# A change to a kernel

A Trainium2 kernel in raw Bass. Each change is traced through the code before it is run; then its result is given, and at the end why.

## The inputs

The reference program's inputs, by name, type and shape:

~~~text
x: float32 [16, 512, 512]
ctx_1024: float32 [16, 512, 512]
g_xattn: float32 [1]
g_ffn: float32 [1]
L0_ffn_w1: float32 [2048, 512]
L0_ffn_b1: float32 [2048]
L0_ffn_w2: float32 [512, 2048]
L0_ffn_b2: float32 [512]
~~~

## The kernel

This version passes the check below. Parts that the changes do not touch are left out, as marked.

~~~python
from contextlib import ExitStack
import concourse.bass as bass
from concourse import mybir
ALU = mybir.AluOpType
ACT = mybir.ActivationFunctionType
F32 = mybir.dt.float32
F32R = mybir.dt.float32r
F16 = mybir.dt.float16
F8 = mybir.dt.float8e4
P = 128
HEADS = 16
LOCAL = 128
NEG = -1e9
EPS = 1e-5
SLOTS = 64
BLK = 4
DC = 4
GRP = 4
JOBS = 2 * GRP
BIG = 3.0e38
ROWS = 3 * (512 // HEADS)
ST_LAG = 10
PV_LAG = 16
FFN_AT = 10
STACK_SLOTS = {1: 7, 2: 23, 3: 39, 0: 55}
OUT_SLOTS = {0: 31, 1: 47, 2: 63, 3: 15}
RSTD2_SLOT = 18
NORM_SLOTS = {0: 32, 1: 48, 2: 0, 3: 16}
XT_SLOTS = {0: 19, 1: 20, 2: 21, 3: 23}
NORM2_SLOTS = {0: 18, 1: 19, 2: 20, 3: 21}
STATS1_SLOTS = {0: 42, 1: 43, 2: 47, 3: 49}
Q_SLOTS = {0: 45, 1: 46, 2: 50, 3: 51}
Q_HI_SLOTS = {0: 47, 1: 48, 2: 51, 3: 52}
Q_LO_SLOTS = {0: 49, 1: 50, 2: 52, 3: 53}
K_SLOTS = {0: 47, 1: 48, 2: 49, 3: 50}
def window(qb):
    lo, hi = max(0, qb - 1), min(BLK - 1, qb + 1)
    return lo, hi - lo + 1, (lo - qb + 1) * P
def bank_jobs():
    jobs = []
    for g, slots in STACK_SLOTS.items():
        for j in range(JOBS):
            jobs.append((slots + j, 1, "stack", 1 if g == 0 else 0, g * JOBS + j))
    for g, n in OUT_SLOTS.items():
        jobs.append((n, 1, "out", -1 if g == 3 else 0, g))
    for tb in (0, 2):
        jobs.append((XT_SLOTS[tb], 1, "xt", -1, tb))
    for u in range(SLOTS // GRP):
        n = GRP * u + GRP + 1
        jobs.append((n % SLOTS, 0, "nmax", -(n // SLOTS), u))
    return sorted(jobs)
def flamingo_block(nc, x, ctx_in, g_xattn, g_ffn, w1, b1, w2, b2, out):
    NB, N, D = x.shape
    F = w1.shape[0]
    FT = F // P
    DH = D // HEADS
    SCALE = float(DH) ** -0.5
    assert N == BLK * P and D == DC * P and HEADS * BLK == SLOTS and FT * 3 + 16 == SLOTS
    def exists(s, rel):
        return 0 <= s + rel < NB
    with ExitStack() as stack:
        def sb(name, shape, dt):
            return stack.enter_context(nc.sbuf_tensor(name, shape, dt))
        def sem(name):
            return stack.enter_context(nc.semaphore(name))
        ctx_sb = [sb(f"ctx_sb{i}", [P, BLK, D], F32) for i in range(2)]
        x1 = [sb(f"x1_{i}", [P, BLK, D], F32) for i in range(2)]
        xr = sb("xr", [P, 2, D], F32)
        norm = sb("norm", [P, 2, D], F32)
        q_split = sb("q_split", [P, BLK, HEADS, 3, DH], F16)
        k_split = sb("k_split", [P, BLK, HEADS, 3, DH], F16)
        q_stack = sb("q_stack", [P, 2, GRP, N], F16)
        k_stack = sb("k_stack", [P, 2, GRP, N], F16)
        w1_hi = sb("w1_hi", [P, DC, F], F32R)
        w1_lo = sb("w1_lo", [P, DC, F], F32R)
        w2_q = sb("w2_q", [P, FT, D], F8)
# ... lines 77 to 83 left out
        attn = sb("attn", [P, BLK, P], F32)
# ... lines 85 to 88 left out
        ident16 = sb("ident16", [P, P], F16)
# ... lines 90 to 94 left out
        sums = sb("sums", [P, BLK, HEADS], F32)
        rsum = sb("rsum", [P, BLK, GRP], F32)
        stats1 = sb("stats1", [P, BLK, 6], F32)
        aggr1 = sb("aggr1", [P, BLK, 2], F32)
# ... lines 99 to 105 left out
        s_bank = [stack.enter_context(nc.psum_tensor(f"s_bank{i}", [P, 512], F32)) for i in range(2)]
        t_bank = [stack.enter_context(nc.psum_tensor(f"t_bank{i}", [P, 512], F32)) for i in range(2)]
        f_bank = [stack.enter_context(nc.psum_tensor(f"f_bank{i}", [P, 512], F32)) for i in range(2)]
        o_bank = stack.enter_context(nc.psum_tensor("o_bank", [P, 512], F32))
        m_bank = stack.enter_context(nc.psum_tensor("m_bank", [P, 512], F32))
        consts_ready = sem("consts_ready")
        picks_ready = sem("picks_ready")
# ... lines 113 to 119 left out
        ctx_landed = sem("ctx_landed")
        x1_landed = [sem(f"x1_landed{i}") for i in range(BLK)]
        xr_landed = [sem(f"xr_landed{i}") for i in range(2)]
        stored = [sem(f"stored{i}") for i in range(2)]
        scores_done = sem("scores_done")
        nmaxT_done = sem("nmaxT_done")
        st_done = sem("st_done")
        pv_done = sem("pv_done")
        stack_done = sem("stack_done")
        outT_done = sem("outT_done")
# ... lines 130 to 134 left out
        nmax_rows = sem("nmax_rows")
        stacked = sem("stacked")
        out_copied = sem("out_copied")
        rsum_done = sem("rsum_done")
        attn_done = sem("attn_done")
        x1_done = sem("x1_done")
        stats1_done, aggr1_done, veps1_done = sem("stats1_done"), sem("aggr1_done"), sem("veps1_done")
# ... lines 142 to 148 left out
        exp_done = sem("exp_done")
# ... lines 150 to 158 left out
        jobs = bank_jobs()
        w_pieces = FT + D // P * (F // 512)
        assert w_pieces == SLOTS // 2
        x_rows = x.rearrange("b (t p) d -> b t p d", p=P)
# ... lines 163 to 166 left out
        def shifted(n, lag):
            return (0, n - lag) if n >= lag else (-1, n - lag + SLOTS)
        def pairs():
            found = []
            for u in range(BLK * HEADS // GRP):
                kb = u % BLK
                lo, width, _ = window(kb)
                if kb > 0:
                    found.append((u, 0, True))
                if kb < BLK - 1:
                    found.append((u, (width - 1) * P, False))
            return found
        selects = pairs()
        def last_select(u):
            return sum(1 for v, _, _ in selects if v <= u)
        def xt_bank(tb):
            return m_bank if tb % 2 == 0 else f_bank[tb // 2 ^ 1]
        def pipeline(eng, body):
            for it in range(-1, 4):
                body(it, it)
            with eng.Fori(4, NB - 2, 2) as i:
                body(4, i)
                body(5, i + 1)
            for it in range(NB - 2, NB + 2):
                body(it, it)
        block = stack.enter_context(nc.Block())
        @block.sync
        def _(sp):
            for i, src in enumerate((g_xattn, g_ffn)):
                sp.dma_start(gates[:, i:i + 1], src.rearrange("(a n) -> a n", a=1).broadcast_to([P, 1])).then_inc(small_in, 16)
            sp.dma_start(b1_sb[:], b1.rearrange("(t p) -> p t", p=P), allow_slow_non_contiguous=True).then_inc(small_in, 16)
            sp.dma_start(norm[:, 1, :], b2.rearrange("(a n) -> a n", a=1).broadcast_to([P, D])).then_inc(small_in, 16)
            def body(s, e):
                if exists(s, 1):
                    if exists(s, -1):
                        sp.wait_ge(pv_done, e * 16)
                        sp.wait_ge(k_hi_done, (e + 1) * BLK)
                    sp.dma_start(ctx_sb[(s + 1) % 2][:], ctx_rows[e + 1]).then_inc(ctx_landed, 16)
                for tb in range(BLK):
                    if exists(s, -2):
                        sp.wait_ge(y_done, (e - 2) * BLK + tb + 1)
                        sp.dma_start(out_rows[e - 2, tb], y[:, tb % 2, :]).then_inc(stored[tb % 2], 16)
                    if exists(s, 0):
                        sp.dma_start(x1[s % 2][:, tb, :], x_rows[e, tb]).then_inc(x1_landed[tb], 16)
                if exists(s, 1):
                    for tb in range(BLK):
                        if tb >= 2:
                            sp.wait_ge(q_done, (e + 1) * BLK + tb - 1)
                        elif exists(s, 0):
                            sp.wait_ge(q_done, e * BLK + tb + 3)
                        sp.dma_start(xr[:, tb % 2, :], x_rows[e + 1, tb]).then_inc(xr_landed[tb % 2], 16)
            pipeline(nc.sync, body)
            for q in stored:
                sp.wait_ge(q, 16 * 2 * NB)
        @block.gpsimd
        def _(pool):
            nc.gpsimd.memset(ident[:], 0.0).then_inc(consts_ready, 1)
            nc.gpsimd.memset(ident16[:], 0.0).then_inc(consts_ready, 1)
            nc.gpsimd.memset(mask[:], 0.0).then_inc(consts_ready, 1)
            nc.gpsimd.memset(mhalf[:], -0.5).then_inc(consts_ready, 1)
            pool.wait_ge(consts_ready, 4)
            for t in (ident, ident16):
                nc.gpsimd.affine_select(out=t[:], in_=t[:], compare_op=ALU.not_equal, fill=1.0, base=0,
                                        pattern=[[-1, P]], channel_multiplier=1).then_inc(consts_ready, 1)
            nc.gpsimd.affine_select(out=mask[:], in_=mask[:], compare_op=ALU.is_ge, fill=NEG / SCALE, base=0,
                                    pattern=[[1, 3 * P]], channel_multiplier=-1).then_inc(consts_ready, 1)
            pool.wait_ge(consts_ready, 7)
            nc.gpsimd.affine_select(out=mask[:], in_=mask[:], compare_op=ALU.is_ge, fill=NEG / SCALE, base=2 * LOCAL,
                                    pattern=[[-1, 3 * P]], channel_multiplier=1).then_inc(consts_ready, 1)
            nc.gpsimd.memset(nmax[:], 0.0).then_inc(picks_ready, 1)
            pool.wait_ge(consts_ready, 8)
            pool.wait_ge(picks_ready, 1)
            nc.gpsimd.memset(k_stack[ROWS:P], 0.0).then_inc(picks_ready, 1)
            pool.wait_ge(picks_ready, 2)
            for part in range(2):
                for buf in range(2):
                    nc.gpsimd.affine_select(out=k_stack[ROWS:P, buf], in_=k_stack[ROWS:P, buf],
                                            compare_op=ALU.not_equal, fill=1.0, base=-GRP * part,
                                            pattern=[[-1, GRP], [0, N]], channel_multiplier=1).then_inc(picks_ready, 1)
                pool.wait_ge(picks_ready, 4 + 2 * part)
            def body(s, e):
                for n in range(SLOTS):
                    r, m = shifted(n, ST_LAG + GRP)
                    if m % GRP == 0 and exists(s, r):
                        u = m // GRP
                        pool.wait_ge(expt_done, (e + r) * SLOTS + m + GRP)
                        pool.sem_inc(waited["pool"], 1)
                        for v, col, before in selects:
                            if v == u:
                                block = probs_t[:, u % 2, :, col:col + P]
                                nc.gpsimd.affine_select(out=block, in_=block, compare_op=ALU.is_ge, fill=0.0, base=0,
                                                        pattern=[[0, GRP], [1 if before else -1, P]],
                                                        channel_multiplier=-1 if before else 1).then_inc(sel_done, 1)
                    if n == RSTD2_SLOT and exists(s, -1):
                        pool.wait_ge(veps2_done, e)
                        nc.gpsimd.tensor_tensor(rstd2[:], veps2[:], mhalf[:], ALU.pow).then_inc(rstd2_done, 1)
                    if exists(s, 1):
                        for tb in range(BLK):
                            if n == STATS1_SLOTS[tb]:
                                pool.wait_ge(veps1_done, (e + 1) * BLK + tb + 1)
                                nc.gpsimd.tensor_tensor(rstd1[:, tb:tb + 1], veps1[:, tb:tb + 1], mhalf[:, tb:tb + 1],
                                                        ALU.pow).then_inc(rstd1_done, 1)
                            if n == K_SLOTS[tb]:
                                pool.wait_ge(k_hi_done, (e + 1) * BLK + tb + 1)
                                nc.gpsimd.tensor_tensor(k_split[:, tb, :, 2, :],
                                                        ctx_sb[(s + 1) % 2][:, tb, :].rearrange("p (h d) -> p h d", h=HEADS),
                                                        k_split[:, tb, :, 0, :], ALU.subtract).then_inc(k_lo_done, 1)
            pipeline(nc.gpsimd, body)
        @block.scalar
        def _(act):
            def load_weights(k):
                t, c = divmod(k - FT, F // 512)
                src = w1_rows[k] if k < FT else w2_rows[t, c]
                act.dma_start(y[:, k % 2, :], src).then_inc(w_in[k % 2], 16)
# ... lines 281 to 284 left out
            def body(s, e):
                for n in range(SLOTS):
                    if exists(s, -1) and n - 1 in XT_SLOTS.values():
                        tb = [k for k in XT_SLOTS if XT_SLOTS[k] == n - 1][0]
                        act.wait_ge(xT_done, (e - 1) * BLK + tb + 1)
                        if tb == 0 and exists(s, -2):
                            act.wait_ge(ffn1_done, (e - 1) * FT)
                        nc.scalar.activation(xt_hi[:, :, tb * P:(tb + 1) * P],
                                             xt_bank(tb)[:].rearrange("p (c t) -> p c t", c=DC),
                                             ACT.Copy).then_inc(xt_hi_done, 1)
                    r, m = shifted(n, FFN_AT + 3)
                    if m >= 16 and (m - 16) % 3 == 0 and exists(s, r - 1):
                        f = (m - 16) // 3
                        act.wait_ge(ffn1_done, (e + r - 1) * FT + f + 1)
                        act.sem_inc(waited["act"], 1)
                        nc.scalar.activation(hq[:, f, :], f_bank[f % 2][:], ACT.Relu, bias=b1_sb[:, f:f + 1],
                                             saturate=False).then_inc(hq_done, 1)
                    r, m = shifted(n, ST_LAG + 1)
                    if exists(s, r):
                        u, width = m // GRP, window(m // GRP % BLK)[1]
                        act.wait_ge(st_done, (e + r) * SLOTS + m + 1)
                        if u >= 2 and m % GRP == 0:
                            act.wait_ge(pv_done, (e + r) * 16 + u - 1)
                        elif m % GRP == 0 and exists(s, r - 1):
                            act.wait_ge(pv_done, (e + r - 1) * 16 + 15 + u)
                        nc.scalar.activation(probs_t[:, u % 2, m % GRP, 0:width * P], t_bank[m % 2][:, 0:width * P],
                                             ACT.Exp, scale=SCALE).then_inc(expt_done, 1)
                    if exists(s, 0):
                        g, qb, h = n // 16, n // GRP % BLK, n // 16 * GRP + n % GRP
                        width = window(qb)[1]
                        act.wait_ge(max_done, e * SLOTS + n + 1)
                        scaled = masked[:, n % 2, 0:width * P]
                        nc.scalar.activation(scaled, scaled, ACT.Exp, bias=nbias[:, n:n + 1], scale=-1.0,
                                             accum_out=sums[:, qb, h:h + 1]).then_inc(exp_done, 1)
                    if exists(s, 1) and n in K_SLOTS.values():
                        tb = [k for k in K_SLOTS if K_SLOTS[k] == n][0]
                        if tb == 0:
                            act.wait_ge(ctx_landed, (e + 2) * 16)
                            if exists(s, 0):
                                act.wait_ge(stack_done, (e + 1) * BLK * JOBS)
                        nc.scalar.activation(k_split[:, tb, :, 0, :],
                                             ctx_sb[(s + 1) % 2][:, tb, :].rearrange("p (h d) -> p h d", h=HEADS),
                                             ACT.Copy).then_inc(k_hi_done, 1)
                    if exists(s, 1) and n in Q_HI_SLOTS.values():
                        tb = [k for k in Q_HI_SLOTS if Q_HI_SLOTS[k] == n][0]
                        act.wait_ge(q_done, (e + 1) * BLK + tb + 1)
                        nc.scalar.activation(q_split[:, tb, :, 0, :],
                                             norm[:, tb % 2, :].rearrange("p (h d) -> p h d", h=HEADS), ACT.Copy).then_inc(q_hi_done, 1)
                    if s == 0 and n % 2 == 1:
                        k = n // 2
                        act.wait_ge(w_t, k + 1)
                        if k + 2 < w_pieces:
                            load_weights(k + 2)
                        src = f_bank[k % 2][:].rearrange("p (c t) -> p c t", c=4)
                        if k < FT:
                            nc.scalar.activation(w1_hi[:, :, k * P:(k + 1) * P], src, ACT.Copy).then_inc(w_hi, 1)
                        else:
                            t, c = (k - FT) // (F // 512), (k - FT) % (F // 512)
                            nc.scalar.activation(w2_q[:, 4 * c:4 * c + 4, t * P:(t + 1) * P], src, ACT.Copy,
                                                 saturate=False).then_inc(w_hi, 1)
            pipeline(nc.scalar, body)
        @block.vector
        def _(dve):
            dve.wait_ge(small_in, 64)
            nc.vector.tensor_copy(b2_q[:], norm[:, 1, :]).then_inc(b2_ready, 1)
            def body(s, e):
                for n in range(SLOTS):
                    for slot, _, kind, rel, idx in jobs:
                        if kind == "stack" and slot == n - 1 and exists(s, rel):
                            g, j = idx // JOBS, idx % JOBS
                            dve.wait_ge(stack_done, (e + rel) * BLK * JOBS + idx + 1)
                            dst = (q_stack, k_stack)[j % 2]
                            nc.vector.tensor_copy(dst[0:ROWS, g % 2, j // 2, :], m_bank[0:ROWS, :].bitcast(F16)[:, 0:N]
                                                  ).then_inc(stacked, 1)
                    if exists(s, 0):
                        qb = n // GRP % BLK
                        _, width, col = window(qb)
                        dve.wait_ge(scores_done, e * SLOTS + n + 1)
                        if n >= 2 or exists(s, -1):
                            dve.wait_ge(exp_done, e * SLOTS + n - 1)
                        if n == 0 and s == 0:
                            dve.wait_ge(consts_ready, 8)
                        dve.sem_inc(waited["dve"], 1)
                        nc.vector.tensor_tensor_reduce(masked[:, n % 2, 0:width * P], s_bank[n % 2][:, 0:width * P],
                                                       mask[:, col:col + width * P], -SCALE, BIG, ALU.add, ALU.min,
                                                       accum_out=nbias[:, n:n + 1]).then_inc(max_done, 1)
                    if n % GRP == GRP - 1 and exists(s, 0):
                        u = n // GRP
                        dve.wait_ge(max_done, e * SLOTS + n + 1)
                        if u == 0 and s == 0:
                            dve.wait_ge(picks_ready, 6)
                        if u >= 2 or exists(s, -1):
                            dve.wait_ge(nmaxT_done, e * 16 + u - 1)
                        unit = nbias[:, n - GRP + 1:n + 1]
                        high, low = nmax[:, u % 2, 0:GRP], nmax[:, u % 2, GRP:2 * GRP]
                        nc.vector.tensor_scalar(high, unit, 1 / SCALE, None, ALU.mult).then_inc(nmax_hi_done, 1)
                        dve.wait_ge(nmax_hi_done, e * 16 + u + 1)
                        nc.vector.scalar_tensor_tensor(out=low, in0=unit, scalar=1 / SCALE, in1=high, op0=ALU.mult,
                                                       op1=ALU.subtract).then_inc(nmax_done, 1)
                    r, m = shifted(n, GRP + 1)
                    if m % GRP == 0 and exists(s, r):
                        u, g, qb = m // GRP, m // 16, m // GRP % BLK
                        dve.wait_ge(nmaxT_done, (e + r) * 16 + u + 1)
                        nc.vector.tensor_copy(
                            q_stack[ROWS:P, g % 2, :, qb * P:(qb + 1) * P],
                            m_bank[ROWS:P, :].bitcast(F16)[:, 0:P].unsqueeze(1).broadcast_to([P - ROWS, GRP, P])
                        ).then_inc(nmax_rows, 1)
                    r, m = shifted(n, PV_LAG + 1)
                    if m % 16 == 12 and exists(s, r):
                        g = m // 16
                        dve.wait_ge(pv_done, (e + r) * 16 + 4 * g + 4)
                        if g > 0 or exists(s, r - 1):
                            dve.wait_ge(outT_done, (e + r) * BLK + g)
                        nc.vector.tensor_copy(out_t[:], o_bank[:]).then_inc(out_copied, 1)
                    for g, slot in NORM_SLOTS.items():
                        r = -1 if g >= 2 else 0
                        if slot == n and exists(s, r):
                            dve.wait_ge(exp_done, (e + r) * SLOTS + 16 * (g + 1))
                            nc.vector.reciprocal(rsum[:], sums[:, :, g * GRP:(g + 1) * GRP]).then_inc(rsum_done, 1)
                            dve.wait_ge(rsum_done, (e + r) * BLK + g + 1)
                            dve.wait_ge(outT_done, (e + r) * BLK + g + 1)
                            nc.vector.tensor_tensor(attn[:].rearrange("p t (h d) -> p t h d", h=GRP),
                                                    m_bank[:].rearrange("p (t h d) -> p t h d", t=BLK, h=GRP),
                                                    rsum[:].unsqueeze(3).broadcast_to([P, BLK, GRP, DH]),
                                                    ALU.mult).then_inc(attn_done, 1)
                            dve.wait_ge(attn_done, (e + r) * BLK + g + 1)
                            if g == 0:
                                for q in x1_landed:
                                    dve.wait_ge(q, (e + r + 1) * 16)
                                dve.wait_ge(gates_ready, 1)
                            cols = x1[(s + r) % 2][:, :, g * P:(g + 1) * P]
                            nc.vector.scalar_tensor_tensor(out=cols, in0=attn[:], scalar=tg[:, 0:1], in1=cols,
                                                           op0=ALU.mult, op1=ALU.add).then_inc(x1_done, 1)
                    if exists(s, -1):
                        if n in (16, 17):
                            for tb in (2 * (n - 16), 2 * (n - 16) + 1):
                                dve.wait_ge(x1_done, e * BLK)
                                nc.vector.bn_stats(stats2[:, tb, :], x1[(s - 1) % 2][:, tb, :]).then_inc(stats2_done, 1)
                        if n == 17:
                            for tb in range(BLK):
                                dve.wait_ge(stats2_done, (e - 1) * BLK + tb + 1)
                                dve.sem_inc(waited["dve"], 1)
                                nc.vector.bn_aggr(aggr2[:, tb, :], stats2[:, tb, :]).then_inc(aggr2_done, 1)
                            dve.wait_ge(aggr2_done, e * BLK)
                            nc.vector.tensor_scalar(veps2[:], aggr2[:, :, 1], EPS, None, ALU.add
                                                    ).then_inc(veps2_done, 1)
                        if n in NORM2_SLOTS.values():
# ... lines 432 to 436 left out
                            nc.vector.tensor_scalar(norm[:, tb % 2, :], x1[(s - 1) % 2][:, tb, :], aggr2[:, tb, 0:1],
                                                    rstd2[:, tb:tb + 1], ALU.subtract, ALU.mult).then_inc(norm2_done, 1)
                        if n - 1 in XT_SLOTS.values():
                            tb = [k for k in XT_SLOTS if XT_SLOTS[k] == n - 1][0]
# ... lines 441 to 461 left out
                    if exists(s, 1):
                        for tb in range(BLK):
                            if n == STATS1_SLOTS[tb]:
                                dve.wait_ge(xr_landed[tb % 2], (e + 1) * 32 + 16 * (tb // 2) + 16)
                                nc.vector.bn_stats(stats1[:, tb, :], xr[:, tb % 2, :]).then_inc(stats1_done, 1)
                                dve.wait_ge(stats1_done, (e + 1) * BLK + tb + 1)
                                dve.sem_inc(waited["dve"], 1)
                                nc.vector.bn_aggr(aggr1[:, tb, :], stats1[:, tb, :]).then_inc(aggr1_done, 1)
                                dve.wait_ge(aggr1_done, (e + 1) * BLK + tb + 1)
                                nc.vector.tensor_scalar(veps1[:, tb:tb + 1], aggr1[:, tb, 1:2], EPS, None, ALU.add
# ... lines 472 to 476 left out
                            if n == Q_LO_SLOTS[tb]:
                                dve.wait_ge(q_hi_done, (e + 1) * BLK + tb + 1)
                                nc.vector.tensor_tensor(q_split[:, tb, :, 1, :],
                                                        norm[:, tb % 2, :].rearrange("p (h d) -> p h d", h=HEADS),
                                                        q_split[:, tb, :, 0, :], ALU.subtract).then_inc(q_lo_done, 1)
                                nc.vector.tensor_copy(q_split[:, tb, :, 2, :], q_split[:, tb, :, 0, :]
                                                      ).then_inc(q_dup_done, 1)
                            if n == Q_SLOTS[tb]:
                                dve.wait_ge(rstd1_done, (e + 1) * BLK + tb + 1)
                                if tb >= 2:
                                    dve.wait_ge(q_lo_done, (e + 1) * BLK + tb - 1)
                                nc.vector.tensor_scalar(norm[:, tb % 2, :], xr[:, tb % 2, :], aggr1[:, tb, 0:1],
                                                        rstd1[:, tb:tb + 1], ALU.subtract, ALU.mult).then_inc(q_done, 1)
                    if s == 0 and n % 2 == 1 and n // 2 < FT:
                        k = n // 2
                        dve.wait_ge(w_hi, k + 1)
                        cols = (slice(None), slice(None), slice(k * P, (k + 1) * P))
                        nc.vector.tensor_tensor(w1_lo[cols], f_bank[k % 2][:].rearrange("p (c t) -> p c t", c=4),
# ... lines 495 to 497 left out
        def _(pe):
            pe.wait_ge(consts_ready, 8)
            def wait_bank(s, e, at):
                for back in range(1, 3 * len(jobs)):
                    shift, k = divmod(at - back, len(jobs))
                    _, _, kind, rel, idx = jobs[k]
                    if exists(s + shift, rel):
                        b = e + shift + rel
                        if kind == "stack":
                            pe.wait_ge(stacked, b * BLK * JOBS + idx + 1)
                        elif kind == "out":
                            pe.wait_ge(attn_done, b * BLK + idx + 1)
                        elif kind == "nmax":
                            pe.wait_ge(nmax_rows, b * 16 + idx + 1)
                        else:
                            pe.wait_ge(xt_lo_done, b * BLK + idx + 1)
                        return
            def transpose_norm(bank, b, tb):
                pe.wait_ge(norm2_done, b * BLK + tb + 1)
                for c in range(DC):
                    last = nc.tensor.transpose(bank[:, c * P:(c + 1) * P], norm[:, tb % 2, c * P:(c + 1) * P], ident[:])
                last.then_inc(xT_done, 1)
            def bank_job(s, e, at):
                _, _, kind, rel, idx = jobs[at]
                wait_bank(s, e, at)
                b = e + rel
                if kind == "stack":
                    g, j = idx // JOBS, idx % JOBS
                    h = g * GRP + j // 2
                    if idx == 0:
                        pe.wait_ge(q_lo_done, (b + 1) * BLK)
                        pe.wait_ge(q_dup_done, (b + 1) * BLK)
                        pe.wait_ge(k_dup_done, (b + 1) * BLK)
                        pe.wait_ge(k_lo_done, (b + 1) * BLK)
                    src = (q_split, k_split)[j % 2]
                    for tb in range(BLK):
                        last = nc.tensor.transpose(m_bank[0:ROWS, :].bitcast(F16)[:, tb * P:(tb + 1) * P],
                                                   src[:, tb, h, :, :].rearrange("p a d -> p (a d)"), ident16[:])
                    last.then_inc(stack_done, 1)
                elif kind == "out":
                    pe.wait_ge(out_copied, b * BLK + idx + 1)
                    for tb in range(BLK):
                        last = nc.tensor.transpose(m_bank[:, tb * P:(tb + 1) * P], out_t[:, tb * P:(tb + 1) * P],
                                                   ident[:])
                    last.then_inc(outT_done, 1)
                elif kind == "nmax":
                    pe.wait_ge(nmax_done, b * 16 + idx + 1)
                    nc.tensor.transpose(m_bank[ROWS:P, :].bitcast(F16)[:, 0:P], nmax[:, idx % 2, :],
                                        ident16[:]).then_inc(nmaxT_done, 1)
                else:
                    transpose_norm(xt_bank(idx), b, idx)
            def ffn(s, e, n, half):
                back, n = shifted(n, FFN_AT)
                s, e = s + back, e + back
                if n < 16:
                    if exists(s, -2):
                        tb, b = n // 4, e - 2
                        for k in range(2 * half, 2 * half + 2):
                            f = n % 4 * 4 + k
                            if tb == 0:
                                if f == 0:
                                    pe.wait_ge(hq_done, b * FT + FT - 1)
                                if f == 12:
                                    pe.wait_ge(hq_done, (b + 1) * FT)
                            elif f == 0:
                                if tb == 1:
                                    pe.wait_ge(hq_done, (b + 1) * FT)
                                elif tb == 2 or not exists(s, -1):
                                    pe.wait_ge(y16_done, b * BLK + tb - 1)
                                else:
                                    pe.wait_ge(xt_lo_done, (b + 1) * BLK + 2)
                            if f == 0 or (f == 12 and tb == 0):
                                pe.sem_inc(waited["pe"], 1)
                            last = nc.tensor.matmul(f_bank[tb % 2][:], hq[:, f, tb * P:(tb + 1) * P], w2_q[:, f, :],
                                                    start=(f == 0), stop=(f == FT - 1))
                        if f == FT - 1:
                            last.then_inc(ffn2_done, 1)
                elif exists(s, -1):
                    f, b = (n - 16) // 3, e - 1
                    for k in range(2 * half, 2 * half + 2):
                        i = (n - 16) % 3 * 4 + k
                        if i == 0:
                            if f == 0:
                                pe.wait_ge(xt_lo_done, (b + 1) * BLK)
                                if s == 1:
                                    pe.wait_ge(w_hi, w_pieces)
                                    pe.wait_ge(w_lo, FT)
                            if f >= 2:
                                pe.wait_ge(hq_done, b * FT + f - 1)
                            elif exists(s, -2):
                                pe.wait_ge(y16_done, (b - 1) * BLK + f + 3)
                        w, xt = ((w1_hi, xt_hi), (w1_hi, xt_lo), (w1_lo, xt_hi))[i // DC]
                        last = nc.tensor.matmul(f_bank[f % 2][:], w[:, i % DC, f * P:(f + 1) * P], xt[:, i % DC, :],
                                                start=(i == 0), stop=(i == 11))
                    if i == 11:
                        last.then_inc(ffn1_done, 1)
            def body(s, e):
                for n in range(SLOTS):
                    if exists(s, 0):
                        g, qb, h4 = n // 16, n // GRP % BLK, n % GRP
                        lo, width, _ = window(qb)
                        if n % 16 == 0:
                            pe.wait_ge(stacked, e * BLK * JOBS + (g + 1) * JOBS)
                        if n >= 2 or exists(s, -1):
                            pe.wait_ge(max_done, e * SLOTS + n - 1)
                        nc.tensor.matmul(s_bank[n % 2][:, 0:width * P], q_stack[0:ROWS, g % 2, h4, qb * P:(qb + 1) * P],
                                         k_stack[0:ROWS, g % 2, h4, lo * P:(lo + width) * P],
                                         start=True, stop=True).then_inc(scores_done, 1)
                    ffn(s, e, n, 0)
                    for at, (slot, end, _, rel, _) in enumerate(jobs):
                        if slot == n and not end and exists(s, rel):
                            bank_job(s, e, at)
                    r, m = shifted(n, ST_LAG)
                    if exists(s, r):
                        g, kb, h4 = m // 16, m // GRP % BLK, m % GRP
                        lo, width, _ = window(kb)
                        if h4 == 0:
                            pe.wait_ge(nmax_rows, (e + r) * 16 + g * BLK + min(kb + 2, BLK))
                        if m >= 2 or exists(s, r - 1):
                            pe.wait_ge(expt_done, (e + r) * SLOTS + m - 1)
                        nc.tensor.matmul(t_bank[m % 2][:, 0:width * P], k_stack[:, g % 2, h4, kb * P:(kb + 1) * P],
                                         q_stack[:, g % 2, h4, lo * P:(lo + width) * P],
                                         start=True, stop=True).then_inc(st_done, 1)
                    ffn(s, e, n, 1)
                    r, m = shifted(n, PV_LAG)
                    if m % GRP == 0 and exists(s, r):
# ... lines 624 to 628 left out
                        for first, count in ([(0, width)] if kb in (0, BLK - 1) else [(0, 2), (2, 1)]):
                            for h4 in range(GRP):
                                h = u // BLK * GRP + h4
                                last = nc.tensor.matmul(
# ... lines 633 to 635 left out
                                    start=(kb == 0), stop=(kb == BLK - 1))
                        last.then_inc(pv_done, 1)
                    for at, (slot, end, _, rel, _) in enumerate(jobs):
                        if slot == n and end and exists(s, rel):
# ... lines 640 to 656 left out
_INS = ["x", "ctx_1024", "g_xattn", "g_ffn", "L0_ffn_w1", "L0_ffn_b1", "L0_ffn_w2", "L0_ffn_b2"]
def kernel(**inputs):
# ... lines 659 to 664 left out
    for name in _INS:
        a = _np.ascontiguousarray(inputs[name])
        arrays[f"in_{name}"] = a
        args.append(nc.dram_tensor(f"in_{name}", a.shape, _mybir.dt.from_np(a.dtype), kind="ExternalInput").ap())
    shape = inputs["x"].shape
    args.append(nc.dram_tensor("out_y", shape, _mybir.dt.float32, kind="ExternalOutput").ap())
# ... lines 671 to 674 left out
~~~

## The check

Each version is built for the chip and then run in the instruction-level simulator with its race detector on. The run must end, and the outputs must be finite and agree with the reference within bounds. A version can fail by a data race, a semaphore race, a deadlock, NaN or inf, wrong values, a read of memory that it has not written, or a refusal by the build. The simulator fills memory that was never written with NaN and refuses most reads of bytes that still belong to an earlier tile.

## Change 1, to the kernel above

~~~diff
--- before.py
+++ after.py
@@ -16,7 +16,6 @@
 BLK = 4
 DC = 4
 GRP = 4
-JOBS = 2 * GRP
 BIG = 3.0e38
 ROWS = 3 * (512 // HEADS)
 ST_LAG = 10
@@ -39,8 +38,8 @@
 def bank_jobs():
     jobs = []
     for g, slots in STACK_SLOTS.items():
-        for j in range(JOBS):
-            jobs.append((slots + j, 1, "stack", 1 if g == 0 else 0, g * JOBS + j))
+        for h4 in range(GRP):
+            jobs.append((slots + 2 * h4, 1, "stack", 1 if g == 0 else 0, g * GRP + h4))
     for g, n in OUT_SLOTS.items():
         jobs.append((n, 1, "out", -1 if g == 3 else 0, g))
     for tb in (0, 2):
@@ -69,8 +68,7 @@
         norm = sb("norm", [P, 2, D], F32)
         q_split = sb("q_split", [P, BLK, HEADS, 3, DH], F16)
         k_split = sb("k_split", [P, BLK, HEADS, 3, DH], F16)
-        q_stack = sb("q_stack", [P, 2, GRP, N], F16)
-        k_stack = sb("k_stack", [P, 2, GRP, N], F16)
+        stacks = sb("stacks", [P, 2, GRP, 2, N], F16)
         w1_hi = sb("w1_hi", [P, DC, F], F32R)
         w1_lo = sb("w1_lo", [P, DC, F], F32R)
         w2_q = sb("w2_q", [P, FT, D], F8)
@@ -197,6 +195,9 @@
             sp.dma_start(b1_sb[:], b1.rearrange("(t p) -> p t", p=P), allow_slow_non_contiguous=True).then_inc(small_in, 16)
             sp.dma_start(norm[:, 1, :], b2.rearrange("(a n) -> a n", a=1).broadcast_to([P, D])).then_inc(small_in, 16)
             def body(s, e):
+                if s == -1:
+                    for tb in range(BLK):
+                        sp.dma_start(x1[0][:, tb, :], x_rows[0, tb]).then_inc(x1_landed[tb], 16)
                 if exists(s, 1):
                     if exists(s, -1):
                         sp.wait_ge(pv_done, e * 16)
@@ -206,13 +207,13 @@
                     if exists(s, -2):
                         sp.wait_ge(y_done, (e - 2) * BLK + tb + 1)
                         sp.dma_start(out_rows[e - 2, tb], y[:, tb % 2, :]).then_inc(stored[tb % 2], 16)
-                    if exists(s, 0):
+                    if exists(s, 0) and s > 0:
                         sp.dma_start(x1[s % 2][:, tb, :], x_rows[e, tb]).then_inc(x1_landed[tb], 16)
-                if exists(s, 1):
+                if exists(s, 1) and s >= 0:
                     for tb in range(BLK):
                         if tb >= 2:
                             sp.wait_ge(q_done, (e + 1) * BLK + tb - 1)
-                        elif exists(s, 0):
+                        elif s > 0:
                             sp.wait_ge(q_done, e * BLK + tb + 3)
                         sp.dma_start(xr[:, tb % 2, :], x_rows[e + 1, tb]).then_inc(xr_landed[tb % 2], 16)
             pipeline(nc.sync, body)
@@ -234,16 +235,6 @@
             nc.gpsimd.affine_select(out=mask[:], in_=mask[:], compare_op=ALU.is_ge, fill=NEG / SCALE, base=2 * LOCAL,
                                     pattern=[[-1, 3 * P]], channel_multiplier=1).then_inc(consts_ready, 1)
             nc.gpsimd.memset(nmax[:], 0.0).then_inc(picks_ready, 1)
-            pool.wait_ge(consts_ready, 8)
-            pool.wait_ge(picks_ready, 1)
-            nc.gpsimd.memset(k_stack[ROWS:P], 0.0).then_inc(picks_ready, 1)
-            pool.wait_ge(picks_ready, 2)
-            for part in range(2):
-                for buf in range(2):
-                    nc.gpsimd.affine_select(out=k_stack[ROWS:P, buf], in_=k_stack[ROWS:P, buf],
-                                            compare_op=ALU.not_equal, fill=1.0, base=-GRP * part,
-                                            pattern=[[-1, GRP], [0, N]], channel_multiplier=1).then_inc(picks_ready, 1)
-                pool.wait_ge(picks_ready, 4 + 2 * part)
             def body(s, e):
                 for n in range(SLOTS):
                     r, m = shifted(n, ST_LAG + GRP)
@@ -321,7 +312,7 @@
                         if tb == 0:
                             act.wait_ge(ctx_landed, (e + 2) * 16)
                             if exists(s, 0):
-                                act.wait_ge(stack_done, (e + 1) * BLK * JOBS)
+                                act.wait_ge(stack_done, (e + 1) * HEADS)
                         nc.scalar.activation(k_split[:, tb, :, 0, :],
                                              ctx_sb[(s + 1) % 2][:, tb, :].rearrange("p (h d) -> p h d", h=HEADS),
                                              ACT.Copy).then_inc(k_hi_done, 1)
@@ -330,8 +321,9 @@
                         act.wait_ge(q_done, (e + 1) * BLK + tb + 1)
                         nc.scalar.activation(q_split[:, tb, :, 0, :],
                                              norm[:, tb % 2, :].rearrange("p (h d) -> p h d", h=HEADS), ACT.Copy).then_inc(q_hi_done, 1)
-                    if s == 0 and n % 2 == 1:
-                        k = n // 2
+                    r, m = shifted(n, 1)
+                    if s + r == 0 and m % 2 == 1:
+                        k = m // 2
                         act.wait_ge(w_t, k + 1)
                         if k + 2 < w_pieces:
                             load_weights(k + 2)
@@ -345,17 +337,29 @@
             pipeline(nc.scalar, body)
         @block.vector
         def _(dve):
+            dve.wait_ge(consts_ready, 8)
+            for buf in range(2):
+                high, low = (ident16[ROWS:P, c:c + GRP].unsqueeze(2).broadcast_to([P - ROWS, GRP, N])
+                             for c in (ROWS, ROWS + GRP))
+                nc.vector.tensor_tensor(stacks[ROWS:P, buf, :, 1, :], high, low, ALU.add).then_inc(picks_ready, 1)
             dve.wait_ge(small_in, 64)
             nc.vector.tensor_copy(b2_q[:], norm[:, 1, :]).then_inc(b2_ready, 1)
             def body(s, e):
                 for n in range(SLOTS):
                     for slot, _, kind, rel, idx in jobs:
                         if kind == "stack" and slot == n - 1 and exists(s, rel):
-                            g, j = idx // JOBS, idx % JOBS
-                            dve.wait_ge(stack_done, (e + rel) * BLK * JOBS + idx + 1)
-                            dst = (q_stack, k_stack)[j % 2]
-                            nc.vector.tensor_copy(dst[0:ROWS, g % 2, j // 2, :], m_bank[0:ROWS, :].bitcast(F16)[:, 0:N]
-                                                  ).then_inc(stacked, 1)
+                            dve.wait_ge(stack_done, (e + rel) * HEADS + idx + 1)
+                            nc.vector.tensor_copy(
+                                stacks[0:ROWS, idx // GRP % 2, idx % GRP],
+                                m_bank[0:ROWS, :].bitcast(F16).rearrange("p (a t) -> p a t", a=2)).then_inc(stacked, 1)
+                    r, m = shifted(n, GRP + 1)
+                    if m % GRP == 0 and exists(s, r):
+                        u, g, qb = m // GRP, m // 16, m // GRP % BLK
+                        dve.wait_ge(nmaxT_done, (e + r) * 16 + u + 1)
+                        nc.vector.tensor_copy(
+                            stacks[ROWS:P, g % 2, :, 0, qb * P:(qb + 1) * P],
+                            m_bank[ROWS:P, :].bitcast(F16)[:, 0:P].unsqueeze(1).broadcast_to([P - ROWS, GRP, P])
+                        ).then_inc(nmax_rows, 1)
                     if exists(s, 0):
                         qb = n // GRP % BLK
                         _, width, col = window(qb)
@@ -372,7 +376,7 @@
                         u = n // GRP
                         dve.wait_ge(max_done, e * SLOTS + n + 1)
                         if u == 0 and s == 0:
-                            dve.wait_ge(picks_ready, 6)
+                            dve.wait_ge(picks_ready, 3)
                         if u >= 2 or exists(s, -1):
                             dve.wait_ge(nmaxT_done, e * 16 + u - 1)
                         unit = nbias[:, n - GRP + 1:n + 1]
@@ -381,14 +385,6 @@
                         dve.wait_ge(nmax_hi_done, e * 16 + u + 1)
                         nc.vector.scalar_tensor_tensor(out=low, in0=unit, scalar=1 / SCALE, in1=high, op0=ALU.mult,
                                                        op1=ALU.subtract).then_inc(nmax_done, 1)
-                    r, m = shifted(n, GRP + 1)
-                    if m % GRP == 0 and exists(s, r):
-                        u, g, qb = m // GRP, m // 16, m // GRP % BLK
-                        dve.wait_ge(nmaxT_done, (e + r) * 16 + u + 1)
-                        nc.vector.tensor_copy(
-                            q_stack[ROWS:P, g % 2, :, qb * P:(qb + 1) * P],
-                            m_bank[ROWS:P, :].bitcast(F16)[:, 0:P].unsqueeze(1).broadcast_to([P - ROWS, GRP, P])
-                        ).then_inc(nmax_rows, 1)
                     r, m = shifted(n, PV_LAG + 1)
                     if m % 16 == 12 and exists(s, r):
                         g = m // 16
@@ -462,8 +458,12 @@
                     if exists(s, 1):
                         for tb in range(BLK):
                             if n == STATS1_SLOTS[tb]:
-                                dve.wait_ge(xr_landed[tb % 2], (e + 1) * 32 + 16 * (tb // 2) + 16)
-                                nc.vector.bn_stats(stats1[:, tb, :], xr[:, tb % 2, :]).then_inc(stats1_done, 1)
+                                if s == -1:
+                                    dve.wait_ge(x1_landed[tb], 16)
+                                else:
+                                    dve.wait_ge(xr_landed[tb % 2], e * 32 + 16 * (tb // 2) + 16)
+                                rows = x1[0][:, tb, :] if s == -1 else xr[:, tb % 2, :]
+                                nc.vector.bn_stats(stats1[:, tb, :], rows).then_inc(stats1_done, 1)
                                 dve.wait_ge(stats1_done, (e + 1) * BLK + tb + 1)
                                 dve.sem_inc(waited["dve"], 1)
                                 nc.vector.bn_aggr(aggr1[:, tb, :], stats1[:, tb, :]).then_inc(aggr1_done, 1)
@@ -485,10 +485,12 @@
                                 dve.wait_ge(rstd1_done, (e + 1) * BLK + tb + 1)
                                 if tb >= 2:
                                     dve.wait_ge(q_lo_done, (e + 1) * BLK + tb - 1)
-                                nc.vector.tensor_scalar(norm[:, tb % 2, :], xr[:, tb % 2, :], aggr1[:, tb, 0:1],
+                                rows = x1[0][:, tb, :] if s == -1 else xr[:, tb % 2, :]
+                                nc.vector.tensor_scalar(norm[:, tb % 2, :], rows, aggr1[:, tb, 0:1],
                                                         rstd1[:, tb:tb + 1], ALU.subtract, ALU.mult).then_inc(q_done, 1)
-                    if s == 0 and n % 2 == 1 and n // 2 < FT:
-                        k = n // 2
+                    r, m = shifted(n, 2)
+                    if s + r == 0 and m % 2 == 1 and m // 2 < FT:
+                        k = m // 2
                         dve.wait_ge(w_hi, k + 1)
                         cols = (slice(None), slice(None), slice(k * P, (k + 1) * P))
                         nc.vector.tensor_tensor(w1_lo[cols], f_bank[k % 2][:].rearrange("p (c t) -> p c t", c=4),
@@ -504,7 +506,7 @@
                     if exists(s + shift, rel):
                         b = e + shift + rel
                         if kind == "stack":
-                            pe.wait_ge(stacked, b * BLK * JOBS + idx + 1)
+                            pe.wait_ge(stacked, b * HEADS + idx + 1)
                         elif kind == "out":
                             pe.wait_ge(attn_done, b * BLK + idx + 1)
                         elif kind == "nmax":
@@ -522,17 +524,16 @@
                 wait_bank(s, e, at)
                 b = e + rel
                 if kind == "stack":
-                    g, j = idx // JOBS, idx % JOBS
-                    h = g * GRP + j // 2
                     if idx == 0:
                         pe.wait_ge(q_lo_done, (b + 1) * BLK)
                         pe.wait_ge(q_dup_done, (b + 1) * BLK)
                         pe.wait_ge(k_dup_done, (b + 1) * BLK)
                         pe.wait_ge(k_lo_done, (b + 1) * BLK)
-                    src = (q_split, k_split)[j % 2]
-                    for tb in range(BLK):
-                        last = nc.tensor.transpose(m_bank[0:ROWS, :].bitcast(F16)[:, tb * P:(tb + 1) * P],
-                                                   src[:, tb, h, :, :].rearrange("p a d -> p (a d)"), ident16[:])
+                    for a, src in enumerate((q_split, k_split)):
+                        for tb in range(BLK):
+                            col = a * N + tb * P
+                            last = nc.tensor.transpose(m_bank[0:ROWS, :].bitcast(F16)[:, col:col + P],
+                                                       src[:, tb, idx, :, :].rearrange("p a d -> p (a d)"), ident16[:])
                     last.then_inc(stack_done, 1)
                 elif kind == "out":
                     pe.wait_ge(out_copied, b * BLK + idx + 1)
@@ -597,16 +598,16 @@
                         g, qb, h4 = n // 16, n // GRP % BLK, n % GRP
                         lo, width, _ = window(qb)
                         if n % 16 == 0:
-                            pe.wait_ge(stacked, e * BLK * JOBS + (g + 1) * JOBS)
+                            pe.wait_ge(stacked, e * HEADS + (g + 1) * GRP)
                         if n >= 2 or exists(s, -1):
                             pe.wait_ge(max_done, e * SLOTS + n - 1)
-                        nc.tensor.matmul(s_bank[n % 2][:, 0:width * P], q_stack[0:ROWS, g % 2, h4, qb * P:(qb + 1) * P],
-                                         k_stack[0:ROWS, g % 2, h4, lo * P:(lo + width) * P],
+                        nc.tensor.matmul(s_bank[n % 2][:, 0:width * P], stacks[0:ROWS, g % 2, h4, 0, qb * P:(qb + 1) * P],
+                                         stacks[0:ROWS, g % 2, h4, 1, lo * P:(lo + width) * P],
                                          start=True, stop=True).then_inc(scores_done, 1)
-                    ffn(s, e, n, 0)
                     for at, (slot, end, _, rel, _) in enumerate(jobs):
                         if slot == n and not end and exists(s, rel):
                             bank_job(s, e, at)
+                    ffn(s, e, n, 0)
                     r, m = shifted(n, ST_LAG)
                     if exists(s, r):
                         g, kb, h4 = m // 16, m // GRP % BLK, m % GRP
@@ -615,8 +616,8 @@
                             pe.wait_ge(nmax_rows, (e + r) * 16 + g * BLK + min(kb + 2, BLK))
                         if m >= 2 or exists(s, r - 1):
                             pe.wait_ge(expt_done, (e + r) * SLOTS + m - 1)
-                        nc.tensor.matmul(t_bank[m % 2][:, 0:width * P], k_stack[:, g % 2, h4, kb * P:(kb + 1) * P],
-                                         q_stack[:, g % 2, h4, lo * P:(lo + width) * P],
+                        nc.tensor.matmul(t_bank[m % 2][:, 0:width * P], stacks[:, g % 2, h4, 1, kb * P:(kb + 1) * P],
+                                         stacks[:, g % 2, h4, 0, lo * P:(lo + width) * P],
                                          start=True, stop=True).then_inc(st_done, 1)
                     ffn(s, e, n, 1)
                     r, m = shifted(n, PV_LAG)
~~~

### Trace

1. Inventory, in diff order.
- `JOBS` is removed. `bank_jobs` emits 4 stack jobs per group, at `slots + 2*h4`, with idx `g*GRP+h4`.
- `q_stack` and `k_stack` become `stacks [P,2,GRP,2,N]` F16.
- SP: `x1[0]` loads at s=-1; xr is no longer loaded for block 0.
- Pool: the memset and selects of the k rows, with their waits, are removed.
- ACT: the `stack_done` wait becomes `(e+1)*HEADS`; weight evacuation is one slot later.
- DVE: new `tensor_tensor` fills rows 96..127 of the k half; `picks_ready` target is 3; one copy moves q and k; the nmax copy precedes the reduce; block 0 stats and q read `x1[0]`; w1_lo is two slots behind.
- PE: a stack job is 8 transposes; `stacked` counts by 16 per block; jobs with end=0 precede ffn half 0; matmuls read `stacks`.

2. Sizes and leftover names. The old pair took 2 × (2·4·512·2) = 16 KiB per partition and the new tensor takes 2·4·2·512·2 = 16 KiB, so space is unchanged. Every printed use of `JOBS`, `q_stack` and `k_stack` is rewritten. Omitted lines are not guessed at.

3. Constant rows. ROWS = 96. `ident16[96:128, 96:100]` is 1 where r == h, and columns 100..103 give 1 where r == h+4. Their sum is what the two removed affine selects produced with base 0 and -4. The operands are `[32,4,512]` with a zero-step last dim, and the output `stacks[96:128, buf, :, 1, :]` is `[32,4,512]`. Both SBUF inputs start at partition 96, the same quadrant, so the Vector-engine hang over inputs in different quadrants, described in the Trainium skill (VectorE: DVE Perf Modes), does not arise. Is ident16 complete? `dve.wait_ge(consts_ready, 8)` precedes the reads, and its 8th increment is issued after Pool's wait for 7, which covers the ident16 select.

4. `picks_ready`: Pool's nmax memset gives 1 and DVE gives 2, total 3. The wait `picks_ready, 3` needs all of them, so no subset can meet it. PE's t matmul reads the constant rows only after `nmax_rows`, which DVE raises after that wait. The removed Pool waits also covered mhalf and nmax. mhalf stays covered by `consts_ready, 4`, and nmax by the wait for 3.

5. Does the wider transpose fit m_bank? Columns run to a=1, tb=3: 512+384+128 = 1024 F16 = 2048 bytes, exactly one bank. Each transpose writes 128 columns from an even start, so each pair of 2-byte elements fills an aligned word. The DVE copy reads `[96,2,512]` into `stacks[0:96, buf, h4]`, also `[96,2,512]`. A 2-byte read from PSUM is allowed.

6. Bank chain. There are 16+4+2+16 = 38 jobs. Around group 1: stack 7, nmax 9, stack 9, stack 11, nmax 13, stack 13, out 15, nmax 17. Each waits for its predecessor's evacuation: DVE handles stack 7 at n=8, nmax at n=9, stack 9 at n=10. The next stretch is xt 19, nmax 21, xt 21, stack 23, nmax 25. No two jobs share (slot, end). The wrap out 63, nmax 1 waits for `attn_done` from DVE n=0. PE and DVE therefore never hold m_bank together.

7. Can the earlier nmax copy deadlock? At DVE n=4u+5 it needs PE's slot-n nmax job. Before that job PE needs `max_done` n-1, meaning reduces through n-2, already issued. The preceding bank job is evacuated by DVE n-1 at latest: n=21 needs xt_lo at DVE 20, fed by ACT at slot 20, which first needs reduce 19. n=17 needs norm at DVE 16; n=33 needs DVE 32; n=1 needs DVE 0. The job's own `nmax_done` comes from slot 4u+3. ffn half 0 of that slot now follows the job, which removes a dependency. PE's t matmul with h4=0 falls at slot 4v+10 and needs at latest the copy from DVE 4v+9. No cycle appears. At s=0, n=5 the search reaches stack idx 3 of block 0, `stacked` ≥ 4, done at s=-1 n=62.

8. Is a stack overwritten too early? Group 2 shares buf 0 with group 0. For h4=0, the last t matmul of group 0 is m=12 at slot 22 and the job is at the end of slot 23. For h4=1: m=13 at 23, job 25. For h4=2: 24, job 27. For h4=3: 25, job 29. The k half is now replaced one slot sooner than before, yet still behind these. `stack_done` orders them, as matmuls complete in program order (TensorE: Matmul & The Clock Gate). The nmax rows of group 2 start at slot 37.

9. Counts. Block b's scores at n=0,16,32,48 wait for 16b+4, +8, +12, +16. Copies land by DVE 62, 14, 30, 46 respectively. ACT at slot 47 waits for `(e+1)*16`; the last such job is at slot 45. That wait also precedes q_hi at 47, protecting `q_split`.

10. Block 0 input. `x1_landed[tb]` reaches 16 from s=-1; s=0 adds none; s=1 takes it to 32. DVE's wait for 16 at s=-1 covers `bn_stats` and the later `tensor_scalar`, and the wait for `(e+r+1)*16` at s=0 still equals 16. The s=1 loads stand behind `pv_done, 16`, past the s=0 waits. DVE first alters `x1[0]` at slot 32 of s=0, long after q was read and `q_done` fed the stacks.

11. xr. At s=0 loads for block 1 go to untouched buffers. tb=2 waits `q_done` 5 = 4 from block 0 plus block 1's first, correct. DVE waits 16 and then 32 at s=0, 48 at s=1: `e*32+16*(tb//2)+16` matches one block fewer. At s=1 tb=0 waits `q_done` 7, block 1's tb=2, correct.

12. Weights. ACT handles piece k at slot 2k+2; k=31 falls at s=1, n=0, where `s+r == 0` holds. DVE handles k=0..15 at 2k+3, last n=33. Could f_bank[1] be reused before ACT's last read? The xt transpose at s=1 needs norm2, and DVE reached it only after `exp_done` for s=1 slot 1, an ACT instruction behind the copy. PE's ffn waits for `w_hi, w_pieces`. The last `load_weights(31)` is at slot 60 of s=0. PE's weight transposes are in omitted lines; the printed delays leave its reuse of a bank two pieces later room and make no visible cycle.

13. Weighing: no fault is found in the printed lines. The riskiest new access is the combined copy overwriting both halves of a stack one slot earlier for k; `dve.wait_ge(stack_done, (e + rel) * HEADS + idx + 1)` closes it. The residual risk is the omitted weight-transpose waits. The forecast is that the version passes.

Verdict before the run: it passes the check (chance of passing: 88 in 100).

### Result

The version failed with a semaphore race.

~~~text
SemaphoreRace: Activation (I-1092) waits for semaphore $110 ctx_landed >= 16, which can be met by SP (I-60) (incremented it to 16) and also by SP (I-61) (incremented it to 32): on hardware the wait may pass after either.
~~~

## Trying a fix

At s=-1 Activation waits for `ctx_landed` (e+2)*16 = 16 at slot 47. SP (I-60) loads block 0's context and raises the semaphore to 16; SP (I-61) is block 1's load at s=0, raising it to 32. Before the change, SP waited between them for `q_done` 1 and 2; the xr transfers behind those counts were queued after I-60. `if exists(s, 1) and s >= 0` removed that detour, and x1 is now queued before I-60, so I-61 follows neither the wait nor the completion it counted. With both loads on `ctx_landed` and the wait counting only the first, the repair must order I-61 after that wait or after the completion it counted. At s=0, `k_hi_done` 4 follows the Activation wait, and s>=1 already waits so. `x1_landed`'s next increments stand behind `pv_done` 16, and xr reloads behind `q_done`.

~~~diff
--- before.py
+++ after.py
@@ -202,4 +202,5 @@
                     if exists(s, -1):
                         sp.wait_ge(pv_done, e * 16)
+                    if exists(s, 0):
                         sp.wait_ge(k_hi_done, (e + 1) * BLK)
                     sp.dma_start(ctx_sb[(s + 1) % 2][:], ctx_rows[e + 1]).then_inc(ctx_landed, 16)
~~~

At s=0 SP now waits for `k_hi_done` 4, whose Activation instructions follow the wait for `ctx_landed` 16, so the increment to 32 cannot meet that wait. Those instructions need only context block 0, already queued; block 0's q work uses x1, also queued, so no printed cycle appears. Later blocks keep both waits, and no count or space changes. A second fault, perhaps in the omitted weight transposes, remains the main risk. Chance of passing: 86 in 100.

The patched version passed the check.

The run confirms that putting `k_hi_done` 4 before block 1's context load closes the race and brings up no second fault; the patched version was not run on a chip. The patch cures the fault and keeps all of change 1. It gives up overlap of that load with block 0's `k_hi` copies. By the order of the printed lines, `ctx_landed` 16 or `k_hi_done` 1 in the same place would do.

## Why change 1 failed

Where two DMAs each raise one semaphore by 16 and a wait for at least 16 counts only the first, the second's increment is safe only if ordered after the wait or after the increment it counted. In the base kernel it was the latter: by the Trainium skill (DMA: Bandwidth & Descriptors), an engine's increment lands after its earlier writes, so the second xr completion behind `q_done` 2 proved context load 0 complete; that the checker credits this is likely.

On hardware ACT could read stale context data: that page says two in-flight DMAs sharing a semaphore can fill the count with mixed engine completions (not run here).

The trace in hindsight. The failure lies between steps 10 and 11. Step 10 recounted `x1_landed`, and step 11 recounted `xr_landed` and `q_done` after saying "At s=0 loads for block 1 go to untouched buffers". Those counts hold, but neither step counted `ctx_landed`. It was assumed that skipping xr for block 0 mattered only to xr's readers.

Writing out SP's printed stream would have shown it: four `x1[0]` loads, context load 0, then context load 1 with no wait. At s=0, `exists(s, 1)` holds and `exists(s, -1)` does not.

Step 13's "no fault is found in the printed lines" is false, and it placed the residual risk in the omitted weight waits. The patched version passed with those waits unchanged.

To carry over. When a change removes or moves a DMA together with its waits on an issuing queue, list the DMAs left there in order. Where two of them raise one semaphore and a wait counts only the first, check that something still orders the second's increment after that wait, or after the first one's full completion.
